# A change to a kernel

A Trainium2 kernel in raw Bass. Each change is traced through the code before it is run; then its result is given, and at the end why.

## The inputs

From the reference program:

~~~python
kernel_name = 'mk_decoder_preln_d2_seqx_r8_ee9d0e'
~~~

The reference program's inputs, by name, type and shape:

~~~text
x: float32 [2, 512, 128]
ctx_1024: float32 [2, 154, 128]
mask_BxSxS2_bk1: bool [2, 512, 154]
L0_attn_w_qkv: float32 [384, 128]
L0_attn_w_proj: float32 [128, 128]
L0_attn_q_norm_w: float32 [8]
L0_attn_k_norm_w: float32 [8]
L0_xattn_Wq: float32 [128, 1024]
L0_xattn_Wk: float32 [128, 1024]
L0_xattn_Wv: float32 [128, 1024]
L0_xattn_Wo: float32 [1024, 128]
L0_xattn_bo: float32 [128]
L0_ffn_ln1_w: float32 [128]
L0_ffn_c_attn_w: float32 [128, 384]
L0_ffn_c_proj_w: float32 [128, 128]
L0_ffn_ln2_w: float32 [128]
L0_ffn_router_w: float32 [128, 8]
L0_ffn_w1: float32 [128, 2048]
L0_ffn_w2: float32 [2048, 128]
L1_xattn_Wq: float32 [128, 128]
L1_xattn_bq: float32 [128]
L1_xattn_Wk: float32 [128, 128]
L1_xattn_bk: float32 [128]
L1_xattn_Wv: float32 [128, 128]
L1_xattn_bv: float32 [128]
L1_ffn_rw1: float32 [128, 128]
L1_ffn_rb1: float32 [128]
L1_ffn_rw2: float32 [128, 8]
L1_ffn_rb2: float32 [8]
L1_ffn_we1: float32 [8, 128, 512]
L1_ffn_be1: float32 [8, 512]
L1_ffn_we2: float32 [8, 512, 128]
L1_ffn_be2: float32 [8, 128]
~~~

## The kernel

This version passes the check below. Parts that the changes do not touch are left out, as marked.

~~~python
from contextlib import ExitStack
import concourse.bass as bass
from concourse import mybir
P = 128
NB = 2
NT = 4
TOK = NT * P
CTX = 154
REM = CTX - P
RP = 32
HC = CTX // 2
H = 16
HD = 8
XD = 64
XC = H * XD // P
NP = H // 2
TERM = 6
SLOT = 64
E = 8
F0 = 256 // P
F1 = 512 // P
EPS_LN = 1e-5
EPS_RMS = 1e-6
LOWEST = -3.4028234663852886e38
SELF_SCALE = HD ** -0.5
X_SCALE = XD ** -0.5
L1X_SCALE = P ** -0.5
ALU = mybir.AluOpType
ACT = mybir.ActivationFunctionType
FP = mybir.dt.float32
BF = mybir.dt.bfloat16
U8 = mybir.dt.uint8
AX = mybir.AxisListType.X
CHUNKS = [[(0, 0)], [(1, 0), (3, 384)], [(2, 0)]]
PT_AT = [0, TOK, 2 * TOK, TOK + 384]
C_ID, C_CAUSAL, C_CAUSALT, C_COS, C_SIN, C_TRI, C_END = 0, 128, 640, 768, 800, 832, 896
def decoder(nc, a, out):
    with ExitStack() as ctx:
        def sb(name, shape, dt=FP):
            return ctx.enter_context(nc.sbuf_tensor(name, shape, dt))
        sems = {}
        def sem(name):
            if name not in sems:
                sems[name] = ctx.enter_context(nc.semaphore(name))
            return sems[name]
        bank = [ctx.enter_context(nc.psum_tensor(f"bank{i}", [P, 512], FP)) for i in range(8)]
        con = sb("con", [P, C_END])
        ident = con[:, C_ID:C_ID + P]
        ident_bf = sb("ident_bf", [P, P], BF)
        causal = con[:, C_CAUSAL:C_CAUSAL + TOK]
# ... lines 51 to 81 left out
        z = sb("z", [P, NB * NT, P])
        zT = sb("zT", [P, NB, TOK])
        ln_stats = sb("ln_stats", [P, NT, 6])
        ln_mv = sb("ln_mv", [P, NT, 2])
# ... lines 86 to 90 left out
        qk = sb("qk", [P, 2, NT * H, HD])
        rest = sb("rest", [P, 2, NT * H, HD])
        sq, rope_b = rest, rest
        rms_v = sb("rms_v", [P, 2 * NT * H])
        rms_l = sb("rms_l", [P, 2 * NT * H])
        rms_0 = sb("rms_0", [P, 2 * NT * H])
        rms_t = sb("rms_t", [P, 2 * NT * H])
        rope_c = sb("rope_c", [P, 2, NT, HD])
        rope_s = sb("rope_s", [P, 2, NT, HD])
        slots = sb("slots", [P, 2, NT * H * SLOT], BF)
        qs, ks = (slots[:, i, :].rearrange("p (n c) -> p n c", c=SLOT) for i in range(2))
        v9 = sb("v9", [P, NT, H, 32])
        o_quad = sb("o_quad", [P, TOK])
        qkT = sb("qkT", [P, 3, 2 * TOK], BF)
        qmT = sb("qmT", [P, 2, TOK], BF)
        s_scr = sb("s_scr", [P, 4, TOK])
        top = sb("top", [P, 2, NT, 2])
        pT = sb("pT", [P, 2, 2, 5 * TOK // 2])
        rsum = sb("rsum", [P, NT, 4])
        o_tok = sb("o_tok", [P, NT, P])
        oT = sb("oT", [P, TOK])
        kTx = sb("kTx", [P, NB, XC, CTX])
        wide = sb("wide", [P, 8, TOK])
        qTx = oxT = hT = wide
        xneg = sb("xneg", [P, 2, 2])
        xsum = sb("xsum", [P, 3, 2])
        xrs = sb("xrs", [P, 3, 2])
        flat = pT[:].rearrange("p a h n -> p (a h n)")
        xpT = flat[:, 0:4 * TOK].rearrange("p (a h q) -> p a h q", a=2, h=2)
        xrT = flat[0:2 * RP, 4 * TOK:6 * TOK].rearrange("p (a q) -> p a q", a=2)
        xp = flat[:, 6 * TOK:6 * TOK + 6 * CTX].rearrange("p (a h k) -> p a h k", a=3, h=2)
        xq = flat[:, 9 * TOK + P:9 * TOK + P + 6 * RP].rearrange("p (a h k) -> p a h k", a=3, h=2)
        xs = flat[:, 8 * TOK:8 * TOK + 4 * CTX].rearrange("p (a h k) -> p a h k", a=2, h=2)
        rT = sb("rT", [P, TOK])
        logit = sb("logit", [P, NT, E])
        g_max = sb("g_max", [P, NT])
# ... lines 127 to 131 left out
        gate = sb("gate", [P, NB, NT, E])
        gateT = sb("gateT", [E, TOK])
        a_max = sb("a_max", [P, NT])
        a_e = wide[:, 0, :].rearrange("p (t c) -> p t c", t=NT)
# ... lines 136 to 152 left out
        def tiles(b):
            return slice(NT * b, NT * b + NT)
# ... lines 155 to 188 left out
        def loaded(eng, group):
            eng.wait_ge(sem(f"load_{group}"), group_size[group])
# ... lines 191 to 200 left out
        def _(sp):
            for group, dst, src in loads:
                if group == "moe1":
                    sp.wait_ge(x_added, 4)
                sp.dma_start(dst, src).then_inc(sem(f"load_{group}"), 16)
            out_v = out.rearrange("b (t p) c -> p (b t) c", p=P)
            for b in range(NB):
                sp.wait_ge(x_added, 12 + b + 1)
                sp.dma_start(out_v[:, tiles(b), :], x[:, tiles(b), :]).then_inc(x_stored, 16)
            sp.wait_ge(x_stored, 16 * NB)
        @block.tensor
        def _(pe):
            mm, tr = nc.tensor.matmul, nc.tensor.transpose
            def context():
                i = 0
                def start():
                    if i >= 4:
                        pe.wait_ge(pre_done, i - 3)
                    return bank[i % 4]
# ... lines 220 to 228 left out
                for b in range(NB):
                    at = b * CTX
                    for w in range(2):
                        o = start()
                        mm(o[:], ctxT[:, at:at + P], wv_x[:, 512 * w:512 * w + 512],
                           start=True, stop=True).then_inc(pre_full, 1)
                        i += 1
                    o = start()
                    by_head = wv_x.rearrange("p (c h d) -> p c h d", h=2, d=XD)
                    for h in range(2):
                        last = mm(o[RP * h:RP * h + REM, :], ctxT[:, at + P:at + CTX], by_head[:, :, h, :],
                                  start=True, stop=True)
                    last.then_inc(pre_full, 1)
                    i += 1
                loaded(pe, "l1kv")
                for b in range(NB):
                    o = start()
                    mm(o[:, 0:CTX], wq_l1[:, 1, :], ctxT[:, b * CTX:b * CTX + CTX],
                       start=True, stop=True).then_inc(pre_full, 1)
                    i += 1
                    for h in range(2):
                        o = start()
                        at = b * CTX + h * HC
                        mm(o[0:HC, 0:P], ctxT[:, at:at + HC], wq_l1[:, 2, :],
                           start=True, stop=True).then_inc(pre_full, 1)
                        i += 1
            def transpose_z(s, b):
                pe.wait_ge(z_ready, 2 * s + b + 1)
                for t in range(NT):
                    last = tr(bank[0][:, t * P:t * P + P], z[:, NT * b + t, :], ident)
                last.then_inc(zT_full, 1)
                pe.wait_ge(zT_ready, zt_index(s, b) + 1)
            def causal_attention(s, b):
                n = 0 if s == 0 else 1
                S = lambda name: sem(f"a{s}_{name}")
                transpose_z(s, b)
                loaded(pe, "att0" if s == 0 else "att2")
                if s == 2 or b == 1:
                    pe.wait_ge(x_added, 2 * s + b)
                for t in range(NT):
                    mm(bank[1 + t][:, 0:3 * P], zT[:, b, t * P:t * P + P], w_qkv[n][:],
                       start=True, stop=True).then_inc(S("qkv_full"), 1)
                pe.wait_ge(S("v_ready"), b + 1)
                pe.wait_ge(S("qk_copied"), 2 * (b + 1))
                def to_qkT(u):
                    g = NP * b + u
                    if u == 0:
                        pe.wait_ge(S("parts_ready"), 3 * (b + 1))
                    if g:
                        pe.wait_ge(S("qkT_ready"), g)
                    o = bank[1][:].bitcast(BF)
                    for i, src in enumerate((qs, ks)):
                        for t in range(NT):
                            at = t * H + 2 * u
                            last = tr(o[:, (NT * i + t) * P:(NT * i + t + 1) * P],
                                      src[:, at:at + 2, :].rearrange("p h c -> p (h c)"), ident_bf[:])
                    last.then_inc(S("qkT_full"), 1)
                def raw_scores(u, some):
                    g = NP * b + u
                    pe.wait_ge(S("qkT_ready"), g + 1)
                    for i in some:
                        n_item = 8 * g + i
                        if n_item >= 2:
                            pe.wait_ge(S("max_done"), n_item - 1)
                        hh, t = i % 2, i // 2
                        r = slice(SLOT * hh, SLOT * hh + SLOT)
                        mm(bank[2 + hh][:, 0:(t + 1) * P], qkT[r, g % 3, t * P:t * P + P],
                           qkT[r, g % 3, TOK:TOK + (t + 1) * P], start=True, stop=True)\
                            .then_inc(S("raw_full"), 1)
                def to_qmT(u):
                    g = NP * b + u
                    pe.wait_ge(S("max_ready"), g + 1)
                    if g:
                        pe.wait_ge(S("qmT_ready"), g)
                    o = bank[0][:].bitcast(BF)
                    for t in range(NT):
                        at = t * H + 2 * u
                        last = tr(o[:, t * P:t * P + P],
                                  qs[:, at:at + 2, :].rearrange("p h c -> p (h c)"), ident_bf[:])
                    last.then_inc(S("qmT_full"), 1)
                def scores(u, c):
                    g = NP * b + u
                    m = 6 * g + c
                    if m >= 3:
                        pe.wait_ge(S("pT_ready"), m - 2)
                    o = bank[4 + m % 3]
                    r = slice(SLOT * (c // 3), SLOT * (c // 3) + SLOT)
                    for j, at in CHUNKS[c % 3]:
                        q0, w = j, (NT - j) * P
                        mm(o[:, at:at + w], qkT[r, g % 3, TOK + j * P:TOK + j * P + P],
                           qmT[r, g % 2, q0 * P:TOK], start=True, stop=False)
                        last = mm(o[:, at:at + P], ident_bf[:], causalT_bf[:], start=False, stop=True)
                    last.then_inc(S("scores_full"), 1)
                def values(u):
                    g = NP * b + u
                    if u % 2 == 0 and g:
                        pe.wait_ge(S("o_done"), g // 2)
                    pe.wait_ge(S("pT_ready"), 6 * (g + 1))
                    for j in range(NT):
                        w = (NT - j) * P
                        for hh in range(2):
                            quarter = 32 * (2 * (u % 2) + hh)
                            last = mm(bank[7][quarter:quarter + 32, j * P:TOK], v9[:, j, 2 * u + hh, :],
                                      pT[:, g % 2, hh, PT_AT[j]:PT_AT[j] + w], start=(j == 0), stop=(j == NT - 1))
                    last.then_inc(S("o_full"), 1)
                def turn_outputs(u):
                    pe.wait_ge(S("quad_ready"), (NP * b + u + 1) // 2)
                    for t in range(NT):
                        last = tr(bank[7][:, t * P:t * P + P], o_quad[:, t * P:t * P + P], ident)
                    last.then_inc(S("quad_full"), 1)
                for u in range(2):
                    to_qkT(u)
                    raw_scores(u, range(8))
                to_qmT(0)
                for u in range(NP + 1):
                    ahead = u + 2 < NP
                    if ahead:
                        to_qkT(u + 2)
                    if u < NP:
                        pe.wait_ge(S("qmT_ready"), NP * b + u + 1)
                        for c in range(3):
                            scores(u, c)
                    if u:
                        values(u - 1)
                    for k in range(4):
                        if ahead:
                            raw_scores(u + 2, (2 * k, 2 * k + 1))
                        if u < NP and k < 3:
                            scores(u, 3 + k)
                    if u + 1 < NP:
                        to_qmT(u + 1)
                    if u and u % 2 == 0:
                        turn_outputs(u - 1)
                pe.wait_ge(S("o_done"), NP // 2 * (b + 1))
                for t in range(NT):
                    last = tr(bank[0][:, t * P:t * P + P], o_tok[:, t, :], ident)
                last.then_inc(S("oT_full"), 1)
                loaded(pe, "proj0" if s == 0 else "att2")
                pe.wait_ge(S("oT_ready"), b + 1)
                for t in range(NT):
                    last = mm(bank[7][:, t * P:t * P + P], oT[:, t * P:t * P + P], w_proj[n][:],
                              start=True, stop=True)
                last.then_inc(S("proj_full"), 1)
            def cross_attention(b):
                S = lambda name: sem(f"x_{name}")
                transpose_z(1, b)
                loaded(pe, "wq_x")
                pe.wait_ge(x_added, 2 + b)
                for c in range(XC):
                    n = XC * b + c
                    if c >= 2:
                        pe.wait_ge(S("q_ready"), n - 1)
                    mm(bank[c % 2][:], wq_x[:, c * P:c * P + P], zT[:, b, :], start=True, stop=True)\
                        .then_inc(S("q_full"), 1)
                pe.wait_ge(S("q_ready"), XC * (b + 1))
                def scores(i):
                    g = XC * NT * b + i
                    c, t = i // NT, i % NT
                    if g >= 2:
                        pe.wait_ge(S("max_done"), g - 1)
                    for hh in range(2):
                        r = slice(XD * hh, XD * hh + XD)
                        last = mm(bank[2 * (g % 2) + hh][:, 0:CTX], qTx[r, c, t * P:t * P + P],
                                  kTx[r, b, c, :], start=True, stop=True)
                    last.then_inc(S("s_full"), 1)
                def transposes(i):
                    g = XC * NT * b + i
                    t = i % NT
                    pe.wait_ge(S("p_normed"), g + 1)
                    if g % 2 == 0 and g >= 4:
                        pe.wait_ge(S("pT_ready"), g // 2 - 1)
                    if t == 0 and g >= 4:
                        pe.wait_ge(S("rT_ready"), g // NT)
                    o = bank[4 + g // 2 % 2]
                    for hh in range(2):
                        at = (2 * (g % 2) + hh) * P
                        last = tr(o[:, at:at + P], xp[:, g % 3, hh, 0:P], ident)
                    if g % 2:
                        last.then_inc(S("pT_full"), 1)
                    last = tr(bank[6][0:2 * RP, t * P:t * P + P], xq[:, g % 3].rearrange("p h k -> p (h k)"), ident)
                    last.then_inc(S("rT_full"), 1)
                def values(c, part):
                    g = XC * b + c
                    if part == 0:
                        pe.wait_ge(S("pT_ready"), 2 * g + 2)
                        if g:
                            pe.wait_ge(S("oT_ready"), g)
                    if part < 2:
                        mm(bank[7][XD * part:XD * part + XD, :], vx[:, b, 2 * c + part, :],
                           xpT[:, g % 2, part, :], start=True, stop=True)
                    else:
                        pe.wait_ge(S("rT_ready"), g + 1)
                        mm(bank[7][:], vr[:, b, c, :], xrT[:, g % 2, :], start=False, stop=True,
                           skip_group_check=True).then_inc(S("o_full"), 1)
# ... lines 423 to 439 left out
            def experts(s, b):
                n, fc = (0, F0) if s == 3 else (1, F1)
                S = lambda name: sem(f"m{s}_{name}")
# ... lines 443 to 449 left out
                else:
                    loaded(pe, "l1r")
                    mm(bank[2][:], rw1[:], zT[:, b, :], start=True, stop=True).then_inc(S("r_full"), 1)
                    pe.wait_ge(S("r_ready"), b + 1)
                    for t in range(NT):
# ... lines 455 to 458 left out
                def hidden(e):
                    for c in range(fc):
                        m = (E * b + e) * fc + c
                        if m >= 4:
                            pe.wait_ge(S("h_ready"), m - 3)
                        f = e * fc + c
                        mm(bank[2 + m % 4][:], w1[n][:, f * P:f * P + P], zT[:, b, :],
                           start=True, stop=True).then_inc(S("h_full"), 1)
                def down(e):
                    g = E * b + e
                    pe.wait_ge(S("h_ready"), (g + 1) * fc)
                    if g >= 2:
                        pe.wait_ge(S("e_done"), g - 1)
                    for t in range(NT):
                        for c in range(fc):
                            last = mm(bank[6 + g % 2][:, t * P:t * P + P],
                                      hT[:, (g * fc + c) % 8, t * P:t * P + P], w2[n][:, e * fc + c, :],
                                      start=(c == 0), stop=(c == fc - 1))
                    last.then_inc(S("e_full"), 1)
# ... lines 478 to 492 left out
            def divergence_attention(b):
                S = lambda name: sem(f"d_{name}")
# ... lines 495 to 521 left out
            def cross_attention_1(b):
                S = lambda name: sem(f"c_{name}")
                transpose_z(5, b)
                pe.wait_ge(x_added, 10 + b)
                mm(bank[1][:], wq_l1[:, 0, :], zT[:, b, :], start=True, stop=True).then_inc(S("q_full"), 1)
                pe.wait_ge(S("q_ready"), b + 1)
                for t in range(NT):
# ... lines 529 to 531 left out
                for t in range(NT):
# ... lines 533 to 537 left out
                    if t % 2:
                        last.then_inc(S("pT_full"), 1)
                pe.wait_ge(S("pT_ready"), 2 * (b + 1))
                for t in range(NT):
                    for h in range(2):
# ... lines 543 to 566 left out
        def _(act):
# ... lines 568 to 570 left out
            def link(ins):
                own_n[0] += 1
                ins.then_inc(own, 1)
                act.wait_ge(own, own_n[0])
            norms = [0]
            def use_log_exp():
                nc.scalar.preload_act_table_set("natural_log_exp_and_others")
            def layer_norm():
                norms[0] += 1
                act.wait_ge(log_in, norms[0])
                link(af(ln_log[:], ln_var[:], ACT.Ln))
                af(ln_r0[:], ln_log[:], ACT.Exp, scale=-0.5).then_inc(log_out, 1)
            def copy_zT(s, b):
                act.wait_ge(zT_full, zt_index(s, b) + 1)
                nc.scalar.copy(zT[:, b, :], bank[0][:]).then_inc(zT_ready, 1)
            def context():
                i = 0
                for b in range(NB):
                    for c in range(XC):
                        i += 1
                        act.wait_ge(pre_full, i)
                        nc.scalar.copy(kTx[:, b, c, :], bank[(i - 1) % 4][:, 0:CTX]).then_inc(pre_done, 1)
                act.wait_ge(setup, 1)
                for b in range(NB):
# ... lines 595 to 602 left out
                    for h in range(2):
                        r = slice(RP * h, RP * h + REM)
                        last = nc.scalar.copy(vr[r, b, :, XD * h:XD * h + XD],
                                              bank[(i - 1) % 4][r, :].rearrange("p (c d) -> p c d", d=XD))
                    last.then_inc(pre_done, 1)
                loaded(act, "cols")
                for b in range(NB):
                    i += 1
                    act.wait_ge(pre_full, i)
                    af(k1T[:, b, :], bank[(i - 1) % 4][:, 0:CTX], ACT.Identity, bias=bk).then_inc(pre_done, 1)
                    for h in range(2):
                        i += 1
                        act.wait_ge(pre_full, i)
                        nc.scalar.copy(v1[:, b, h, :], bank[(i - 1) % 4][0:HC, 0:P]).then_inc(pre_done, 1)
            def causal_attention(s, b):
                S = lambda name: sem(f"a{s}_{name}")
                copy_zT(s, b)
                for t in range(2):
                    act.wait_ge(S("qkv_full"), NT * b + t + 1)
                    rows_t = slice(t * H, t * H + H)
                    src = bank[1 + t][:, 0:3 * P].rearrange("p (j h d) -> p j h d", j=3, h=H)
                    af(qk[:, 0, rows_t, :], src[:, 0], ACT.Copy, scale=1.0 if s == 0 else SELF_SCALE)
                    nc.scalar.copy(qk[:, 1, rows_t, :], src[:, 1])
                    nc.scalar.copy(v9[:, t, :, 0:HD], src[:, 2]).then_inc(S("qk_copied"), 1)
                if s == 0:
                    act.wait_ge(S("rms_in"), b + 1)
                    link(af(rms_l[:], rms_v[:], ACT.Ln))
                    af(rms_0[:], rms_l[:], ACT.Exp, scale=-0.5).then_inc(S("rms_out"), 1)
                act.wait_ge(S("qk_ready"), b + 1)
                n = NT * H
                def parts(i, dst, at, times):
                    src = (qk[:, i] if at == 0 else rest[:, i]).unsqueeze(2).to_broadcast([P, n, times, HD])
                    return nc.scalar.copy(dst[:, :, at:at + times * HD].rearrange("p n (r d) -> p n r d", r=times), src)
                parts(0, qs, 0, 3)
                parts(1, ks, 0, 1).then_inc(S("part1"), 1)
                act.wait_ge(S("rest1"), b + 1)
                parts(0, qs, 3 * HD, 2)
                parts(1, ks, HD, 1).then_inc(S("part2"), 1)
                def copy_qkT(u):
                    g = NP * b + u
                    act.wait_ge(S("qkT_full"), g + 1)
                    nc.scalar.copy(qkT[:, g % 3, :], bank[1][:].bitcast(BF)).then_inc(S("qkT_ready"), 1)
                def copy_qmT(u):
                    g = NP * b + u
                    act.wait_ge(S("qmT_full"), g + 1)
                    nc.scalar.copy(qmT[:, g % 2, :], bank[0][:].bitcast(BF)[:, 0:TOK])\
                        .then_inc(S("qmT_ready"), 1)
                def copy_quad(u):
                    act.wait_ge(S("o_full"), NP * b + u + 1)
                    nc.scalar.copy(o_quad[:], bank[7][:]).then_inc(S("quad_ready"), 1)
                copy_qkT(0)
                copy_qkT(1)
                copy_qmT(0)
                for u in range(NP):
                    g = NP * b + u
                    if g >= 2:
                        act.wait_ge(S("o_full"), g - 1)
                    for c in range(6):
                        m = 6 * g + c
                        act.wait_ge(S("scores_full"), m + 1)
                        at, w = TOK * (c % 3), TOK if c % 3 < 2 else TOK // 2
                        af(pT[:, g % 2, c // 3, at:at + w], bank[4 + m % 3][:, 0:w], ACT.Exp)\
                            .then_inc(S("pT_ready"), 1)
                        if c == 0 and u + 2 < NP:
                            copy_qkT(u + 2)
                        if c == 4 and u and u % 2 == 0:
                            copy_quad(u - 1)
                    if u + 1 < NP:
                        copy_qmT(u + 1)
                copy_quad(NP - 1)
                act.wait_ge(S("oT_full"), b + 1)
                nc.scalar.copy(oT[:, :], bank[0][:]).then_inc(S("oT_ready"), 1)
            def cross_attention(b):
                S = lambda name: sem(f"x_{name}")
                copy_zT(1, b)
                for c in range(XC):
                    act.wait_ge(S("q_full"), XC * b + c + 1)
                    nc.scalar.copy(qTx[:, c, :], bank[c % 2][:]).then_inc(S("q_ready"), 1)
                n = XC * NT
                def exps(i):
                    g = n * b + i
                    act.wait_ge(S("max_done"), g + 1)
                    if g >= 3:
                        act.wait_ge(S("rT_full"), g - 2)
                    for hh in range(2):
                        last = af(xp[:, g % 3, hh, 0:CTX], xs[:, g % 2, hh, :], ACT.Exp,
                                  bias=xneg[:, g % 2, hh:hh + 1], scale=-1.0,
                                  accum_out=xsum[:, g % 3, hh:hh + 1])
                    last.then_inc(S("p_ready"), 1)
                def copy_pT(k):
                    g = n // 2 * b + k
                    act.wait_ge(S("pT_full"), g + 1)
                    if g >= 4:
                        act.wait_ge(S("o_full"), g // 2 - 1)
                    at = g % 2 * 2 * P
                    nc.scalar.copy(xpT[:, g // 2 % 2, :, at:at + 2 * P].rearrange("p h (t q) -> p t h q", t=2),
                                   bank[4 + g % 2][:].rearrange("p (t h q) -> p t h q", t=2, h=2))\
                        .then_inc(S("pT_ready"), 1)
                for i in range(n + 2):
                    if i < n:
                        exps(i)
                    if i >= 3 and i % 2:
                        copy_pT((i - 3) // 2)
            def experts(s, b):
                fc = F0 if s == 3 else F1
                S = lambda name: sem(f"m{s}_{name}")
                copy_zT(s, b)
                if s == 6:
                    act.wait_ge(S("r_full"), b + 1)
                    af(rT[:], bank[2][:], ACT.Silu, bias=rb1).then_inc(S("r_ready"), 1)
                act.wait_ge(S("gate_in"), b + 1)
                af(g_e[:], logit[:], ACT.Exp).then_inc(S("gate_out"), 1)
                for e in range(E):
                    for c in range(fc):
# ... lines 717 to 727 left out
                if s == 6:
                    act.wait_ge(S("gT_full"), b + 1)
                    nc.scalar.copy(gateT[:], bank[0][0:E, :]).then_inc(S("gT_ready"), 1)
            def divergence_attention(b):
                S = lambda name: sem(f"d_{name}")
                act.wait_ge(S("max_ready"), b + 1)
                for t in range(NT):
                    ins = af(a_e[:, t, :], z[:, NT * b + t, :], ACT.Exp, bias=a_max[:, t:t + 1],
                             accum_out=a_sum[:, t:t + 1])
                link(ins)
                af(a_log[:], a_sum[:], ACT.Ln).then_inc(S("log_ready"), 1)
                act.wait_ge(S("nb_ready"), b + 1)
                if b:
# ... lines 741 to 744 left out
                act.wait_ge(S("t_full"), 2 * b + 1)
                nc.scalar.copy(a_pT, bank[0][:]).then_inc(S("t_ready"), 1)
                act.wait_ge(S("t_full"), 2 * b + 2)
                nc.scalar.copy(a_lpT, bank[1][:]).then_inc(S("t_ready"), 1)
                act.wait_ge(S("ent_ready"), b + 1)
                for t in range(NT):
# ... lines 751 to 753 left out
                for t in range(NT):
                    act.wait_ge(S("eT_full"), NT * b + t + 1)
                    nc.scalar.copy(b_pT[:, t, :], bank[t % 2][:]).then_inc(S("eT_ready"), 1)
            def cross_attention_1(b):
                S = lambda name: sem(f"c_{name}")
                copy_zT(5, b)
                act.wait_ge(S("q_full"), b + 1)
                af(oT[:, :], bank[1][:], ACT.Identity, bias=bq).then_inc(S("q_ready"), 1)
                act.wait_ge(S("neg_ready"), b + 1)
                for t in range(NT):
# ... lines 764 to 766 left out
                for i in range(2):
                    act.wait_ge(S("pT_full"), 2 * b + i + 1)
                    nc.scalar.copy(b_pT[0:HC, i, :], bank[4 + i][0:HC, :]).then_inc(S("pT_ready"), 1)
            use_log_exp()
            layer_norm()
# ... lines 772 to 783 left out
        def _(pool):
            for g in range(NB * XC * NT):
                pool.wait_ge(sem("x_rs_ready"), g + 1)
                nc.gpsimd.tensor_tensor(xq[:, g % 3, :, 0:REM], xp[:, g % 3, :, P:CTX],
                                        xrs[:, g % 3, :].unsqueeze(2).to_broadcast([P, 2, REM]), ALU.mult)
                p = xp[:, g % 3, :, 0:P]
                nc.gpsimd.tensor_tensor(p, p, xrs[:, g % 3, :].unsqueeze(2).to_broadcast([P, 2, P]), ALU.mult)\
                    .then_inc(sem("x_p_normed"), 1)
        @block.vector
        def _(dve):
# ... lines 794 to 796 left out
            def link(ins):
                own_n[0] += 1
                ins.then_inc(own, 1)
                dve.wait_ge(own, own_n[0])
            norms = [0]
            def inverse_root(r, r0, var, tmp):
                link(v.tensor_tensor(tmp, r0, r0, ALU.mult))
                link(v.tensor_tensor(tmp, tmp, var, ALU.mult))
                link(v.tensor_scalar(tmp, tmp, -0.5, 1.5, ALU.mult, ALU.add))
                link(v.tensor_tensor(r, r0, tmp, ALU.mult))
            def layer_norm(b, src, dst, weight=None, done=None):
                norms[0] += 1
                for t in range(NT):
# ... lines 810 to 829 left out
            def next_input(s, b):
                if s == 2:
                    loaded(dve, "rows")
                    layer_norm(b, x, y)
                    layer_norm(b, y, z, ln1_w, done=z_ready)
                elif s == 3:
                    layer_norm(b, y, z, ln2_w, done=z_ready)
                else:
                    layer_norm(b, x, z, done=z_ready)
            def make_constants():
# ... lines 840 to 846 left out
                link(v.memset(ks[:, :, TERM * HD:SLOT], 0.0))
                v.memset(ks[:, :, TERM * HD:TERM * HD + 2], 1.0).then_inc(setup, 1)
                loaded(dve, "qk_w")
                link(v.tensor_scalar(qk_w[:, 0, :], qk_w[:, 0, :], SELF_SCALE, None, ALU.mult))
# ... lines 851 to 859 left out
            def causal_attention(s, b):
                S = lambda name: sem(f"a{s}_{name}")
# ... lines 862 to 898 left out
                dve.wait_ge(S("part1"), b + 1)
                v.tensor_tensor(rest[:, 0], qk[:, 0], qs[:, :, 0:HD], ALU.subtract)
                v.tensor_tensor(rest[:, 1], qk[:, 1], ks[:, :, 0:HD], ALU.subtract)\
                    .then_inc(S("rest1"), 1)
                dve.wait_ge(S("rest1"), b + 1)
                dve.wait_ge(S("part2"), b + 1)
                v.tensor_tensor(qs[:, :, 5 * HD:6 * HD], rest[:, 0], qs[:, :, 3 * HD:4 * HD], ALU.subtract)\
                    .then_inc(S("parts_ready"), 1)
                v.tensor_tensor(ks[:, :, 2 * HD:3 * HD], rest[:, 1], ks[:, :, HD:2 * HD], ALU.subtract)
                v.tensor_copy(ks[:, :, 3 * HD:5 * HD], ks[:, :, 0:2 * HD]).then_inc(S("parts_ready"), 1)
                v.tensor_copy(ks[:, :, 5 * HD:6 * HD], ks[:, :, 0:HD]).then_inc(S("parts_ready"), 1)
                def maxima(u):
                    g = NP * b + u
                    for i in range(8):
                        dve.wait_ge(S("raw_full"), 8 * g + i + 1)
                        if 8 * g + i >= 4:
                            dve.wait_ge(S("max_done"), 8 * g + i - 3)
                        hh, t = i % 2, i // 2
                        w = (t + 1) * P
                        v.tensor_tensor_reduce(s_scr[:, i % 4, 0:w], bank[2 + hh][:, 0:w], causal[:, TOK - w:TOK], 1.0,
                                               LOWEST, ALU.add, ALU.max, top[:, g % 2, t, hh:hh + 1])\
                            .then_inc(S("max_done"), 1)
                    dve.wait_ge(S("max_done"), 8 * (g + 1))
                    q_t = qs.rearrange("p (t h) c -> p t h c", t=NT)[:, :, 2 * u:2 * u + 2, :]
                    link(v.tensor_scalar(q_t[:, :, :, TERM * HD], top[:, g % 2], -1.0, None, ALU.mult))
                    v.scalar_tensor_tensor(q_t[:, :, :, TERM * HD + 1], top[:, g % 2], -1.0,
                                           q_t[:, :, :, TERM * HD], ALU.mult, ALU.subtract)\
                        .then_inc(S("max_ready"), 1)
                def outputs(k):
                    dve.wait_ge(S("quad_full"), NP // 2 * b + k + 1)
                    o = bank[7][:].rearrange("p (t h d) -> p t h d", t=NT, h=4)
                    link(v.reciprocal(rsum[:], o[:, :, :, HD]))
                    dst = o_tok[:].rearrange("p t (h d) -> p t h d", h=H)[:, :, 4 * k:4 * k + 4, :]
                    v.tensor_tensor(dst, o[:, :, :, 0:HD], rsum[:].unsqueeze(3).to_broadcast([P, NT, 4, HD]),
                                    ALU.mult).then_inc(S("o_done"), 1)
                maxima(0)
                maxima(1)
                for u in range(NP + 1):
                    if u + 2 < NP:
                        maxima(u + 2)
                    if u and u % 2 == 0:
                        outputs(u // 2 - 1)
                dve.wait_ge(S("proj_full"), b + 1)
                dst = x if s == 0 else y
                v.tensor_tensor(dst[:, tiles(b), :], dst[:, tiles(b), :],
                                bank[7][:].rearrange("p (t c) -> p t c", t=NT), ALU.add).then_inc(x_added, 1)
                dve.wait_ge(x_added, 2 * s + b + 1)
            def cross_attention(b):
                S = lambda name: sem(f"x_{name}")
                n = XC * NT
                if b == 0:
                    loaded(dve, "mask")
                    v.memset(xq, 0.0)
                    link(v.tensor_scalar(mask[:], mask8[:], LOWEST, None, ALU.mult))
                def maxima(i):
                    g = n * b + i
                    t = i % NT
                    dve.wait_ge(S("s_full"), g + 1)
                    if g >= 2:
                        dve.wait_ge(S("p_ready"), g - 1)
                    for hh in range(2):
                        ins = v.tensor_tensor_reduce(xs[:, g % 2, hh, :], bank[2 * (g % 2) + hh][:, 0:CTX],
                                                     mask[:, NT * b + t, :], -X_SCALE, -LOWEST, ALU.add,
                                                     ALU.min, xneg[:, g % 2, hh:hh + 1])
                    ins.then_inc(S("max_done"), 1)
                def invert(i):
                    g = n * b + i
                    dve.wait_ge(S("p_ready"), g + 1)
                    v.reciprocal(xrs[:, g % 3, :], xsum[:, g % 3, :]).then_inc(S("rs_ready"), 1)
                def copy_rT(c):
                    g = XC * b + c
                    dve.wait_ge(S("rT_full"), NT * (g + 1))
                    if g >= 2:
                        dve.wait_ge(S("o_full"), g - 1)
                    v.tensor_copy(xrT[:, g % 2, :], bank[6][0:2 * RP, :]).then_inc(S("rT_ready"), 1)
                def copy_oT(c):
                    g = XC * b + c
                    dve.wait_ge(S("o_full"), g + 1)
                    v.tensor_copy(oxT[:, c, :], bank[7][:]).then_inc(S("oT_ready"), 1)
                for i in range(n + 12):
                    if i < n:
                        maxima(i)
                    if 1 <= i < n + 1:
                        invert(i - 1)
# ... lines 983 to 995 left out
            def experts(s, b):
                S = lambda name: sem(f"m{s}_{name}")
# ... lines 998 to 1049 left out
            def divergence_attention(b):
                S = lambda name: sem(f"d_{name}")
                zb = z[:, tiles(b), :]
                v.tensor_reduce(a_max[:], zb, AX, ALU.max, negate=True).then_inc(S("max_ready"), 1)
                dve.wait_ge(S("max_ready"), b + 1)
                dve.wait_ge(S("log_ready"), b + 1)
                v.tensor_tensor(a_nb[:], a_max[:], a_log[:], ALU.subtract).then_inc(S("nb_ready"), 1)
# ... lines 1057 to 1078 left out
            def cross_attention_1(b):
                S = lambda name: sem(f"c_{name}")
# ... lines 1081 to 1085 left out
                for i in range(2):
                    ins = v.tensor_reduce(c_max[:, 2 * i:2 * i + 2],
                                          bank[2 + i][:, 0:2 * CTX].rearrange("p (t k) -> p t k", t=2), AX, ALU.max)
                link(ins)
                v.tensor_scalar(c_neg[:], c_max[:], -L1X_SCALE, None, ALU.mult).then_inc(S("neg_ready"), 1)
# ... lines 1091 to 1096 left out
                                                 ALU.mult, ALU.add)
                ins.then_inc(x_added, 1)
                dve.wait_ge(x_added, 10 + b + 1)
            loaded(dve, "x")
            for b in range(NB):
                next_input(0, b)
            make_constants()
            dve.wait_ge(pre_done, PRE)
            stages = [lambda b: causal_attention(0, b), cross_attention, lambda b: causal_attention(2, b),
                      lambda b: experts(3, b), divergence_attention, cross_attention_1, lambda b: experts(6, b)]
            for s, stage in enumerate(stages):
                for b in range(NB):
                    stage(b)
                    if s < 6:
                        next_input(s + 1, b)
PRE = NB * (XC + 3 + 3)
def zt_index(s, b):
    return 2 * s + b - (2 if s > 4 else 0)
def kernel(**inputs):
    import numpy as np
    import concourse.bacc as bacc
    from concourse.bass_utils import run_bass_kernel_spmd
    def arr(name):
        return np.asarray(inputs[name])
    con = np.zeros((P, C_END), np.float32)
    r = np.arange(P)
    con[:, C_ID:C_ID + P] = np.eye(P, dtype=np.float32)
    con[:, C_CAUSAL + TOK - P:C_CAUSAL + TOK] = np.where(r[None, :] <= r[:, None], 0.0, -3.0e38)
    con[:, C_CAUSALT:C_CAUSALT + P] = np.where(r[:, None] <= r[None, :], 0.0, -3.0e38)
    freqs = np.float32(32.0) ** (-np.arange(0, HD, 2, dtype=np.float32) / np.float32(HD))
    ang = np.arange(TOK, dtype=np.float32)[:, None] * freqs[None, :].astype(np.float32)
    cs = np.concatenate([np.cos(ang), np.cos(ang)], 1).astype(np.float32)
    sn = np.concatenate([-np.sin(ang), np.sin(ang)], 1).astype(np.float32)
    con[:, C_COS:C_COS + 32] = cs.reshape(NT, P, HD).transpose(1, 0, 2).reshape(P, 32)
    con[:, C_SIN:C_SIN + 32] = sn.reshape(NT, P, HD).transpose(1, 0, 2).reshape(P, 32)
    e = np.arange(E)
    con[:, C_TRI:C_TRI + 64] = (e[None, :] < e[:, None]).astype(np.float32).reshape(1, 64)
    cols = np.concatenate([arr("L1_xattn_bq").reshape(1, P), arr("L1_xattn_bk").reshape(1, P),
                           arr("L1_ffn_rb1").reshape(1, P), arr("L1_ffn_be1").reshape(E * F1, P)]).T
    ins = {
        "x": arr("x"), "con": con, "w_qkvT": arr("L0_attn_w_qkv").T, "w_projT": arr("L0_attn_w_proj").T,
        "qn": arr("L0_attn_q_norm_w").reshape(1, HD), "kn": arr("L0_attn_k_norm_w").reshape(1, HD),
        "ctxT": arr("ctx_1024").reshape(NB * CTX, P).T, "xWq": arr("L0_xattn_Wq"), "xWk": arr("L0_xattn_Wk"),
        "xWv": arr("L0_xattn_Wv"), "xWo": arr("L0_xattn_Wo"), "bo": arr("L0_xattn_bo").reshape(1, P),
        "mask": arr("mask_BxSxS2_bk1"), "ln1": arr("L0_ffn_ln1_w").reshape(1, P),
        "ln2": arr("L0_ffn_ln2_w").reshape(1, P), "c_attn": arr("L0_ffn_c_attn_w"),
        "c_proj": arr("L0_ffn_c_proj_w"), "router": arr("L0_ffn_router_w"), "w1": arr("L0_ffn_w1"),
        "w2": arr("L0_ffn_w2"), "l1_wqkv": np.stack([arr("L1_xattn_Wq"), arr("L1_xattn_Wk"), arr("L1_xattn_Wv")]),
        "bv": arr("L1_xattn_bv").reshape(1, P), "cols": cols, "rw1": arr("L1_ffn_rw1"), "rw2": arr("L1_ffn_rw2"),
        "rb2": arr("L1_ffn_rb2").reshape(1, E), "be2": arr("L1_ffn_be2"),
        "we1": arr("L1_ffn_we1").transpose(1, 0, 2).reshape(P, E * F1 * P),
        "we2": arr("L1_ffn_we2").reshape(E * F1 * P, P),
    }
    nc = bacc.Bacc("TRN2", target_bir_lowering=False, num_devices=1)
    arrays, aps = {}, {}
    for name, value in ins.items():
        value = np.ascontiguousarray(value)
        arrays[f"in_{name}"] = value
        aps[name] = nc.dram_tensor(f"in_{name}", value.shape, mybir.dt.from_np(value.dtype),
                                   kind="ExternalInput").ap()
    out = nc.dram_tensor("out_x", (NB, TOK, P), FP, kind="ExternalOutput").ap()
    decoder(nc, aps, out)
    result = run_bass_kernel_spmd(nc, [arrays], core_ids=[0])
    return result.results[0]["out_x"]
~~~

## The check

Each version is built for the chip and then run in the instruction-level simulator with its race detector on. The run must end, and the outputs must be finite and agree with the reference within bounds. A version can fail by a data race, a semaphore race, a deadlock, NaN or inf, wrong values, a read of memory that it has not written, or a refusal by the build. The simulator fills memory that was never written with NaN and refuses most reads of bytes that still belong to an earlier tile.

## Change 1, to the kernel above

~~~diff
--- before.py
+++ after.py
@@ -103,7 +103,7 @@
         o_quad = sb("o_quad", [P, TOK])
         qkT = sb("qkT", [P, 3, 2 * TOK], BF)
         qmT = sb("qmT", [P, 2, TOK], BF)
-        s_scr = sb("s_scr", [P, 4, TOK])
+        s_scr = sb("s_scr", [P, 4, TOK], BF)
         top = sb("top", [P, 2, NT, 2])
         pT = sb("pT", [P, 2, 2, 5 * TOK // 2])
         rsum = sb("rsum", [P, NT, 4])
@@ -270,48 +270,42 @@
                        start=True, stop=True).then_inc(S("qkv_full"), 1)
                 pe.wait_ge(S("v_ready"), b + 1)
                 pe.wait_ge(S("qk_copied"), 2 * (b + 1))
-                def to_qkT(u):
-                    g = NP * b + u
-                    if u == 0:
+                def turned(kind, u):
+                    i = 3 * NP * b + turn_index(kind, u)
+                    if i >= 2:
+                        pe.wait_ge(S("turn_copied"), i - 1)
+                    return bank[i % 2][:].bitcast(BF)
+                def turn(kind, u):
+                    if kind == "m":
+                        pe.wait_ge(S("max_ready"), NP * b + u + 1)
+                    elif u == 0:
                         pe.wait_ge(S("parts_ready"), 3 * (b + 1))
-                    if g:
-                        pe.wait_ge(S("qkT_ready"), g)
-                    o = bank[1][:].bitcast(BF)
-                    for i, src in enumerate((qs, ks)):
-                        for t in range(NT):
-                            at = t * H + 2 * u
-                            last = tr(o[:, (NT * i + t) * P:(NT * i + t + 1) * P],
-                                      src[:, at:at + 2, :].rearrange("p h c -> p (h c)"), ident_bf[:])
-                    last.then_inc(S("qkT_full"), 1)
+                    o = turned(kind, u)
+                    for t in range(NT):
+                        at = t * H + 2 * u
+                        last = tr(o[:, t * P:t * P + P], (ks if kind == "k" else qs)[:, at:at + 2, :]
+                                  .rearrange("p h c -> p (h c)"), ident_bf[:])
+                    last.then_inc(S("turn_full"), 1)
+                def wait_turned(kind, u):
+                    pe.wait_ge(S("turn_copied"), 3 * NP * b + turn_index(kind, u) + 1)
                 def raw_scores(u, some):
                     g = NP * b + u
-                    pe.wait_ge(S("qkT_ready"), g + 1)
+                    wait_turned("k", u)
                     for i in some:
                         n_item = 8 * g + i
-                        if n_item >= 2:
-                            pe.wait_ge(S("max_done"), n_item - 1)
+                        if n_item >= RAW:
+                            pe.wait_ge(S("max_done"), n_item - RAW + 1)
                         hh, t = i % 2, i // 2
                         r = slice(SLOT * hh, SLOT * hh + SLOT)
-                        mm(bank[2 + hh][:, 0:(t + 1) * P], qkT[r, g % 3, t * P:t * P + P],
+                        mm(bank[2 + n_item % RAW][:, 0:(t + 1) * P], qkT[r, g % 3, t * P:t * P + P],
                            qkT[r, g % 3, TOK:TOK + (t + 1) * P], start=True, stop=True)\
                             .then_inc(S("raw_full"), 1)
-                def to_qmT(u):
-                    g = NP * b + u
-                    pe.wait_ge(S("max_ready"), g + 1)
-                    if g:
-                        pe.wait_ge(S("qmT_ready"), g)
-                    o = bank[0][:].bitcast(BF)
-                    for t in range(NT):
-                        at = t * H + 2 * u
-                        last = tr(o[:, t * P:t * P + P],
-                                  qs[:, at:at + 2, :].rearrange("p h c -> p (h c)"), ident_bf[:])
-                    last.then_inc(S("qmT_full"), 1)
                 def scores(u, c):
                     g = NP * b + u
                     m = 6 * g + c
-                    if m >= 3:
-                        pe.wait_ge(S("pT_ready"), m - 2)
-                    o = bank[4 + m % 3]
+                    if m >= 5 - RAW:
+                        pe.wait_ge(S("pT_ready"), m - 4 + RAW)
+                    o = bank[2 + RAW + m % (5 - RAW)]
                     r = slice(SLOT * (c // 3), SLOT * (c // 3) + SLOT)
                     for j, at in CHUNKS[c % 3]:
                         q0, w = j, (NT - j) * P
@@ -336,29 +330,31 @@
                     for t in range(NT):
                         last = tr(bank[7][:, t * P:t * P + P], o_quad[:, t * P:t * P + P], ident)
                     last.then_inc(S("quad_full"), 1)
-                for u in range(2):
-                    to_qkT(u)
-                    raw_scores(u, range(8))
-                to_qmT(0)
-                for u in range(NP + 1):
-                    ahead = u + 2 < NP
-                    if ahead:
-                        to_qkT(u + 2)
-                    if u < NP:
-                        pe.wait_ge(S("qmT_ready"), NP * b + u + 1)
-                        for c in range(3):
-                            scores(u, c)
-                    if u:
-                        values(u - 1)
-                    for k in range(4):
-                        if ahead:
-                            raw_scores(u + 2, (2 * k, 2 * k + 1))
-                        if u < NP and k < 3:
-                            scores(u, 3 + k)
-                    if u + 1 < NP:
-                        to_qmT(u + 1)
+                turn("q", 0)
+                turn("k", 0)
+                raw_scores(0, range(RAW))
+                turn("q", 1)
+                turn("k", 1)
+                raw_scores(0, range(RAW, 8))
+                raw_scores(1, range(RAW))
+                turn("m", 0)
+                for u in range(NP):
+                    wait_turned("m", u)
+                    for c in range(6):
+                        scores(u, c)
+                        if c + RAW < 8 and u + 1 < NP:
+                            raw_scores(u + 1, (c + RAW,))
+                        if c == 2 and u + 2 < NP:
+                            turn("q", u + 2)
+                            turn("k", u + 2)
                     if u and u % 2 == 0:
                         turn_outputs(u - 1)
+                    if u + 2 < NP:
+                        raw_scores(u + 2, range(RAW))
+                    if u + 1 < NP:
+                        turn("m", u + 1)
+                    values(u)
+                turn_outputs(NP - 1)
                 pe.wait_ge(S("o_done"), NP // 2 * (b + 1))
                 for t in range(NT):
                     last = tr(bank[0][:, t * P:t * P + P], o_tok[:, t, :], ident)
@@ -638,21 +634,18 @@
                 act.wait_ge(S("rest1"), b + 1)
                 parts(0, qs, 3 * HD, 2)
                 parts(1, ks, HD, 1).then_inc(S("part2"), 1)
-                def copy_qkT(u):
+                def copy_turned(kind, u):
                     g = NP * b + u
-                    act.wait_ge(S("qkT_full"), g + 1)
-                    nc.scalar.copy(qkT[:, g % 3, :], bank[1][:].bitcast(BF)).then_inc(S("qkT_ready"), 1)
-                def copy_qmT(u):
-                    g = NP * b + u
-                    act.wait_ge(S("qmT_full"), g + 1)
-                    nc.scalar.copy(qmT[:, g % 2, :], bank[0][:].bitcast(BF)[:, 0:TOK])\
-                        .then_inc(S("qmT_ready"), 1)
+                    i = 3 * NP * b + turn_index(kind, u)
+                    act.wait_ge(S("turn_full"), i + 1)
+                    dst = {"q": qkT[:, g % 3, 0:TOK], "k": qkT[:, g % 3, TOK:2 * TOK], "m": qmT[:, g % 2, :]}
+                    nc.scalar.copy(dst[kind], bank[i % 2][:].bitcast(BF)[:, 0:TOK])\
+                        .then_inc(S("turn_copied"), 1)
                 def copy_quad(u):
                     act.wait_ge(S("o_full"), NP * b + u + 1)
                     nc.scalar.copy(o_quad[:], bank[7][:]).then_inc(S("quad_ready"), 1)
-                copy_qkT(0)
-                copy_qkT(1)
-                copy_qmT(0)
+                for kind, u in (("q", 0), ("k", 0), ("q", 1), ("k", 1), ("m", 0)):
+                    copy_turned(kind, u)
                 for u in range(NP):
                     g = NP * b + u
                     if g >= 2:
@@ -661,14 +654,14 @@
                         m = 6 * g + c
                         act.wait_ge(S("scores_full"), m + 1)
                         at, w = TOK * (c % 3), TOK if c % 3 < 2 else TOK // 2
-                        af(pT[:, g % 2, c // 3, at:at + w], bank[4 + m % 3][:, 0:w], ACT.Exp)\
+                        af(pT[:, g % 2, c // 3, at:at + w], bank[2 + RAW + m % (5 - RAW)][:, 0:w], ACT.Exp)\
                             .then_inc(S("pT_ready"), 1)
-                        if c == 0 and u + 2 < NP:
-                            copy_qkT(u + 2)
-                        if c == 4 and u and u % 2 == 0:
+                        if c == 1 and u and u % 2 == 0:
                             copy_quad(u - 1)
+                        if c in (2, 3) and u + 2 < NP:
+                            copy_turned("q" if c == 2 else "k", u + 2)
                     if u + 1 < NP:
-                        copy_qmT(u + 1)
+                        copy_turned("m", u + 1)
                 copy_quad(NP - 1)
                 act.wait_ge(S("oT_full"), b + 1)
                 nc.scalar.copy(oT[:, :], bank[0][:]).then_inc(S("oT_ready"), 1)
@@ -915,7 +908,7 @@
                             dve.wait_ge(S("max_done"), 8 * g + i - 3)
                         hh, t = i % 2, i // 2
                         w = (t + 1) * P
-                        v.tensor_tensor_reduce(s_scr[:, i % 4, 0:w], bank[2 + hh][:, 0:w], causal[:, TOK - w:TOK], 1.0,
+                        v.tensor_tensor_reduce(s_scr[:, i % 4, 0:w], bank[2 + (8 * g + i) % RAW][:, 0:w], causal[:, TOK - w:TOK], 1.0,
                                                LOWEST, ALU.add, ALU.max, top[:, g % 2, t, hh:hh + 1])\
                             .then_inc(S("max_done"), 1)
                     dve.wait_ge(S("max_done"), 8 * (g + 1))
@@ -932,10 +925,9 @@
                     v.tensor_tensor(dst, o[:, :, :, 0:HD], rsum[:].unsqueeze(3).to_broadcast([P, NT, 4, HD]),
                                     ALU.mult).then_inc(S("o_done"), 1)
                 maxima(0)
-                maxima(1)
                 for u in range(NP + 1):
-                    if u + 2 < NP:
-                        maxima(u + 2)
+                    if u + 1 < NP:
+                        maxima(u + 1)
                     if u and u % 2 == 0:
                         outputs(u // 2 - 1)
                 dve.wait_ge(S("proj_full"), b + 1)
@@ -1109,7 +1101,12 @@
                     stage(b)
                     if s < 6:
                         next_input(s + 1, b)
+RAW = 2
 PRE = NB * (XC + 3 + 3)
+def turn_index(kind, u):
+    if kind == "m":
+        return min(3 * u + 4, 3 * NP - 1)
+    return max(3 * u - 1, 0) + (kind == "k")
 def zt_index(s, b):
     return 2 * s + b - (2 if s > 4 else 0)
 def kernel(**inputs):
~~~

### Trace

1. The diff, in order.
- `s_scr` becomes BF: [P, 4, 512], only smaller.
- PE: `to_qkT`/`to_qmT` become `turned`, `turn`, `wait_turned`. Banks 0 and 1 alternate; semaphores `turn_full` and `turn_copied` replace `qkT_full/ready` and `qmT_full/ready`.
- `raw_scores` and `scores` take banks and distances from `RAW`.
- The PE schedule loop is rewritten; `values(u)` now closes iteration u.
- ACT: `copy_turned` fills `qkT` halves and `qmT`; `copy_quad` moves to c == 1.
- DVE: raw bank expression changes; `maxima` runs one unit ahead instead of two.
- Module: `RAW = 2` and `turn_index`.

2. `s_scr` as bf16. The `tensor_tensor_reduce` output is in SBUF, so the 4-byte PSUM write rule is not touched. The accumulator `top` remains fp32 and its reduction is `ALU.max`, not a sum. The mask -3.0e38 is finite in bf16. Could rounding spoil values? No printed line reads `s_scr`; the result used is `top`. Even a rounded maximum would only shift the softmax: the same shift enters numerator and denominator, and `rsum` divides it out. Whether left-out lines alias `s_scr` is not visible. The builder's rule for this output type is also not printed; the low-precision concern concerns accumulation, and that goes to fp32.

3. `turn_index`, with NP = 8. q0=0, k0=1, q1=2, k1=3, m0=4, q2=5, k2=6, m1=7, q3=8, k3=9, m2=10. At the end q7=20, k7=21, m6=min(22,23)=22, m7=min(25,23)=23. All 24 values occur once. `RAW` and `turn_index` are globals defined before `decoder` is called.
- PE emits q0, k0, q1, k1, m0; iteration 0 emits q2, k2, m1; iteration 5 emits q7, k7, m6; iteration 6 emits m7. That is index order.
- ACT copies five first, then q(u+2) at c=2, k(u+2) at c=3, m(u+1) after c=5. Same order, so each count names one copy.

4. Banks 0 and 1. `turned` waits `turn_copied >= i - 1`, so copy i-2, the last user of bank i%2, is complete. Index 5 needs 4 (k1 copied), index 23 needs 22 (k7 copied). Across batches 24 is even, so parity holds; index 24 needs 23.
- Batch start: `transpose_z` ends in a `zT_ready` wait for bank 0, and `pe.wait_ge(S("qk_copied"), 2 * (b + 1))` covers ACT's reads of banks 1 and 2. Reads of banks 3 and 4 are partly left out behind `v_ready`.
- Batch end: the `oT` transposes write bank 0 after `wait_turned("m", 7)` demanded 24 copies, and the later `oT_ready` wait protects the next `transpose_z`.
- The transposes write bf16 into unit-step runs of 128, even and aligned, which meets the Trainium skill's PSUM page on paired 2-byte transpose writes. ACT reads just the 512 elements written.

5. `qkT` slots, g % 3. The copy of q(u+2) overwrites slot (u-1)%3. Readers are `raw_scores(u-1)` and `scores(u-1)`. ACT has by then waited `scores_full >= 6g + 3`, beyond all six chunks of u-1, and the raw matmuls precede them. The Trainium skill's TensorE page states that matmuls start and complete in program order, so that count covers them. For u=0, b=1, q0 goes to slot 2, last used by g=5. Closed.
- The raw reads wait for k(u), index one past q(u). Scores wait for m(u), later than k(u).
- `qmT` slot (u+1)%2 is refilled after all exps of u, hence after `scores(u-1)`.

6. Raw scores and maxima. With RAW=2, `2 + n_item % 2` equals `2 + hh` since 8g is even. Waits become `n_item - 1`, as earlier. Order: items 0-1, 2-7, 8-9, then in iteration u items 2-7 of u+1 beside c=0..5, then items 0-1 of u+2. Iteration 6 ends item (7,7); nothing is skipped. DVE consumes the same order. Item 10 waits `max_done >= 9`, which frees bank 2 of item 8.
- Does the transpose q(u) read `qs` columns 48 and 49 while `maxima(u)` writes them? The write follows `raw_full` of all eight items, and raw waits for copies of that transpose. m(u) reads after `max_ready >= 8b+u+1`.

7. Scores to exps. `bank[2 + RAW + m % (5 - RAW)]` is 4 + m%3 on both engines. Wait is `m - 2` from m >= 3: the exp of m-3 has freed the bank.

8. Deadlock, iteration 0. PE scores 0, 1, 2 need m0; ACT has copied it. Raw (1,2)-(1,4) need DVE, already in `maxima(1)`. q2 and k2 need counts 4 and 5, both reached. Score 3 needs exp 0; ACT reaches it before its c=2 copy of q2, already issued. Score 5 needs exp 2. Raw(2,0) needs k2 copied, which ACT does after exp 3, and `max_done` 15. m1 needs `max_ready` 2 from `maxima(1)`, complete without later PE work. `values(0)` needs six exps, all fed by issued scores. No cycle.

9. Iteration 2, with quads. `copy_quad(1)` at c=1 waits `o_full >= 2`, met by `values(1)` closing iteration 1. `turn_outputs(1)` waits `quad_ready >= 1`. DVE's order is `maxima(3)`, then `outputs(0)`. Could `values(2)`, waiting `o_done >= 1`, stall behind `maxima(3)`? Raw (3,7) is issued at c=5 of iteration 2, before `values(2)`, and `quad_full` also precedes it. `outputs(0)` therefore runs. From DVE, Raw(4,0..1) need only `max_done` from `maxima(3)`; items (4,2) onward wait until iteration 3, when DVE has left `outputs(0)`. The cycle does not close.

10. Last trip. Iteration 7: no raw, no turns; `turn_outputs(5)` never occurs since 7 is odd (it ran at 6). `values(7)` ends the loop, ACT runs `copy_quad(7)` at `o_full` 8, then `turn_outputs(7)` waits `quad_ready >= 4`; copies were of u=1,3,5,7, four. DVE `outputs(3)` at u=8 gives `o_done` 4, which PE awaits.

11. Bank 7, `o_quad` and `pT`. Full-bank transposes overwrite bank 7 only after `quad_ready`; values of the next even u wait `o_done`, and odd u follows it. For b=1, `o_done >= 4` and the `x_added` wait cover DVE reads. `copy_quad(3)` rewrites `o_quad` after `o_full >= 4`, which PE raises after `turn_outputs(1)`. Exps of u rewrite `pT[g%2]` after `o_full >= g - 1`, i.e. `values(u-2)`, issued two iterations back.
- `rsum`: between `outputs(2)` and `outputs(3)`, `values(6)` waited on `o_done`, so `quad_full` orders the rewrite. DVE's maxima sequence itself is unaltered.

12. Weighing: no fault on the printed lines. The riskiest new access is the shared two-bank rotation for q, k and m, closed by `pe.wait_ge(S("turn_copied"), i - 1)` with equal index order on both engines. The residual doubt is the bf16 scratch output and unseen uses of it. Forecast: the version passes.

Verdict before the run: it passes the check (chance of passing: 90 in 100).

### Result

The version passed the check.

## Why change 1 passed

A near version failed with a data race:

~~~text
PsumBankConflict: PSUM bank conflict (core 0): Activation READ(bank0) and the earlier PE WRITE(bank0) both use PSUM bank 0, partitions 0-31, and nothing orders them: the earlier instruction is PE instruction #46 and engine Activation is only synchronized with PE instructions through #42.
Prior Instruction I-173 :  PE Matmult out=[dt.bfloat16@bank0_set+896:[[1024, 128], [1, 128]]] in=[dt.bfloat16@ident_bf_set:[[128, 128], [1, 128]], dt.bfloat16@slots_set+7168:[[8192, 128], [1, 128]]] start_tensor_calc=True stop_tensor_calc=True is_transpose=True tile_size=(128, 128) tile_position=(0, 0)  update:S[a0_turn_full]++1
[cut]
~~~

From that version to this one (the hunks that bear on the fault; 6 others are left out):

~~~diff
--- before.py
+++ after.py
@@ -275,5 +275,5 @@
                     if i >= 2:
                         pe.wait_ge(S("turn_copied"), i - 1)
-                    return bank[0][:].bitcast(BF)[:, i % 2 * TOK:i % 2 * TOK + TOK]
+                    return bank[i % 2][:].bitcast(BF)
                 def turn(kind, u):
                     if kind == "m":
@@ -294,9 +294,9 @@
                     for i in some:
                         n_item = 8 * g + i
-                        if n_item >= 3:
-                            pe.wait_ge(S("max_done"), n_item - 2)
+                        if n_item >= RAW:
+                            pe.wait_ge(S("max_done"), n_item - RAW + 1)
                         hh, t = i % 2, i // 2
                         r = slice(SLOT * hh, SLOT * hh + SLOT)
-                        mm(bank[1 + n_item % 3][:, 0:(t + 1) * P], qkT[r, g % 3, t * P:t * P + P],
+                        mm(bank[2 + n_item % RAW][:, 0:(t + 1) * P], qkT[r, g % 3, t * P:t * P + P],
                            qkT[r, g % 3, TOK:TOK + (t + 1) * P], start=True, stop=True)\
                             .then_inc(S("raw_full"), 1)
@@ -640,5 +640,5 @@
                     act.wait_ge(S("turn_full"), i + 1)
                     dst = {"q": qkT[:, g % 3, 0:TOK], "k": qkT[:, g % 3, TOK:2 * TOK], "m": qmT[:, g % 2, :]}
-                    nc.scalar.copy(dst[kind], bank[0][:].bitcast(BF)[:, i % 2 * TOK:i % 2 * TOK + TOK])\
+                    nc.scalar.copy(dst[kind], bank[i % 2][:].bitcast(BF)[:, 0:TOK])\
                         .then_inc(S("turn_copied"), 1)
                 def copy_quad(u):
@@ -909,5 +909,5 @@
                         hh, t = i % 2, i // 2
                         w = (t + 1) * P
-                        v.tensor_tensor_reduce(s_scr[:, i % 4, 0:w], bank[1 + (8 * g + i) % 3][:, 0:w], causal[:, TOK - w:TOK], 1.0,
+                        v.tensor_tensor_reduce(s_scr[:, i % 4, 0:w], bank[2 + (8 * g + i) % RAW][:, 0:w], causal[:, TOK - w:TOK], 1.0,
                                                LOWEST, ALU.add, ALU.max, top[:, g % 2, t, hh:hh + 1])\
                             .then_inc(S("max_done"), 1)
~~~

The riskiest place is the rotation of the q, k and m transposes. `pe.wait_ge(S("turn_copied"), i - 1)` lets PE write turn i while ACT may still copy turn i-1. That overlap is safe only if adjacent turns sit in different banks. `return bank[i % 2][:].bitcast(BF)` and ACT's matching read of `bank[i % 2]` provide this: the wait proves copy i-2 done, the last user of that bank.

The near version kept the same wait but put both turns in halves of `bank[0]`. Its message names PE instruction #46 writing at `bank0_set+896` from `slots_set+7168`. In elements, 896 is 512 + 3·128, and 7168 is 4096 + 3·1024, so this is the last transpose of k0, turn 1. The reading pair is not fully printed; it is likely ACT's copy of q0, synchronized through #42, four transposes earlier. The columns were disjoint, but the bank and partitions 0-31 were shared.

The rule comes from the message and from the Trainium skill's PSUM page: two engines must be ordered by bank and quadrant, not by address. Bank 1 became free for odd turns because raw scores moved from `bank[1 + n_item % 3]` to `bank[2 + n_item % RAW]`, on PE and DVE alike. How this version behaves on a chip was not run.

The trace in hindsight. The forecast was right. Step 4 decided it: `turn_copied >= i - 1` completes copy i-2, the last user of bank i%2. Its counts hold: 4 for index 5, 22 for index 23, 23 for index 24. Step 3's order of 24 indices also recounts.

Step 10 is false where it says "`turn_outputs(5)` never occurs since 7 is odd": it does run, at u=6, as its own bracket admits; at u=7 the skipped call would be `turn_outputs(6)`.

Step 2 left the builder's acceptance of a bf16 `s_scr` and unseen uses of it open; the pass settles both for the check. Step 4's cover for banks 3 and 4 rested on left-out lines behind `v_ready`; no race was reported there.

To carry over. When a PSUM staging buffer is double-buffered with a wait that lets the writer run one turn ahead of another engine's reader, check that consecutive turns use different banks, not halves of one bank on the same partitions.
